# Conditioned channel mixing, top-16 gated low-rank FFN, and residual add

A Trainium2 kernel in Tile, and a series of changes to it. Each change is traced through the code, then its result is given.

The kernel takes the 4,096 rows in eight groups of 512 and computes each group's two 1024-wide products as seven Strassen-Winograd parents, `h` for the first and `o` for the second; later groups split the parents again into seven leaves, all but group 1's first two `h` parents. TensorE accumulates in eight PSUM banks, ScalarE copies banks out, VectorE forms operand sums, routing and gates, and GpSimd gathers the conditioned weights. Under `tc.manual_schedule()` each engine follows the written order, and `hooks` place the side work at "mid", "late" and "end" of each `run`. Leaf weights are staged to DRAM tiles and prefetched on `nc.sync` into a ring of `RING` slots in pool `bp`. At group 1 `second_level` closes the `first_group` pools and opens new ones over their bytes, so a new tile waits for the old tiles beneath it.

## The reference

~~~python
import numpy as np
import jax
import jax.numpy as jnp
def _softmax(x, axis=-1):
    return jax.nn.softmax(x, axis=axis)
def _gelu(x):
    return jax.nn.gelu(x, approximate=True)
def _silu(x):
    return jax.nn.silu(x)
def _sigmoid(x):
    return jax.nn.sigmoid(x)
def _layernorm(x, axis=-1, eps=1e-05):
    m = jnp.mean(x, axis=axis, keepdims=True)
    v = jnp.var(x, axis=axis, keepdims=True)
    return (x - m) / jnp.sqrt(v + eps)
def _scatter_add(tgt, idx, src, axis=0):
    return tgt.at[idx].add(src)
def _segment_sum(src, seg, n):
    return jax.ops.segment_sum(src, seg, n)
kernel_name = 'mk_adaln_ffn_d1_seqx_r4_e95f4a'
def setup_inputs(seed: int=0):
    np.random.seed(seed)
    _w = jnp.asarray
    def _rec_inputs():
        import jax
        import jax.numpy as jnp
        _rk = jax.random.key(seed)
        x = -7.109e-05 + 0.9999 * jax.random.normal(jax.random.fold_in(_rk, 1), (64, 64, 1024), jnp.float32)
        _lenS = 64 - jax.random.randint(jax.random.fold_in(_rk, 7), (64,), 0, max(1, 64 // 4) + 1, jnp.int32)
        _lenS2 = 64 - jax.random.randint(jax.random.fold_in(_rk, 8), (64,), 0, max(1, 64 // 4) + 1, jnp.int32)
        itok_B_0_15 = jax.random.randint(jax.random.fold_in(_rk, 11), (64,), 0, 16, jnp.int32)
        return (x, itok_B_0_15)
    x, itok_B_0_15 = _rec_inputs()
    def _L0_cond_setup():
        import jax, jax.numpy as jnp
        import numpy as np
        B, C, T = (64, 64, 1024)
        S, D = (16, 64)
        key = jax.random.key(seed)
        k1, k2, k3 = jax.random.split(key, 3)
        x = jax.random.normal(k1, (B, C, T), dtype=jnp.float32)
        condition = jax.random.randint(k2, (B,), 0, S, dtype=jnp.int64)
        bound = float(np.sqrt(6.0 / C))
        weights = jax.random.uniform(k3, (S, C, D), dtype=jnp.float32, minval=-bound, maxval=bound)
        return {'x': x, 'condition': condition, 'weights': weights}
    _L0_cond_all = _L0_cond_setup()
    _L0_cond_in = {k: v for k, v in _L0_cond_all.items() if k in ('weights',)}
    del _L0_cond_all
    def _L0_ffn_setup():
        import jax, jax.numpy as jnp
        import numpy as np
        BATCH, SEQ, D = (2, 512, 1024)
        K, TOPK, RANK = (64, 16, 16)
        ALPHA = 32.0
        SCALING = ALPHA / RANK
        key = jax.random.key(seed)
        k1, k2, k3, k4 = jax.random.split(key, 4)
        x = jax.random.normal(k1, (BATCH, SEQ, D), dtype=jnp.float32)
        A = jax.random.normal(k2, (K, RANK, D), dtype=jnp.float32) * 0.02
        B = jax.random.normal(k3, (K, D, RANK), dtype=jnp.float32) * 0.02
        Wr = jax.random.normal(k4, (K, D), dtype=jnp.float32) * 0.02
        return {'x': x, 'A': A, 'B': B, 'Wr': Wr}
    _L0_ffn_all = _L0_ffn_setup()
    _L0_ffn_in = {k: v for k, v in _L0_ffn_all.items() if k in ('A', 'B', 'Wr')}
    del _L0_ffn_all
    return {'x': x, 'itok_B_0_15': itok_B_0_15, 'L0_cond_weights': _L0_cond_in['weights'], 'L0_ffn_A': _L0_ffn_in['A'], 'L0_ffn_B': _L0_ffn_in['B'], 'L0_ffn_Wr': _L0_ffn_in['Wr']}
def reference(x, itok_B_0_15, L0_cond_weights, L0_ffn_A, L0_ffn_B, L0_ffn_Wr):
    import jax
    import jax.numpy as jnp
    def _L0_cond_ref(x, condition, weights):
        import jax, jax.numpy as jnp
        import numpy as np
        B, C, T = (64, 64, 1024)
        S, D = (16, 64)
        W = weights[condition]
        return jnp.einsum('bct,bcd->bdt', x, W)
    def _L0_ffn_ref(x, A, B, Wr):
        import jax, jax.numpy as jnp
        import numpy as np
        BATCH, SEQ, D = (2, 512, 1024)
        K, TOPK, RANK = (64, 16, 16)
        ALPHA = 32.0
        SCALING = ALPHA / RANK
        prefix = x.shape[:-1]
        xf = x.reshape(-1, x.shape[-1])
        N = xf.shape[0]
        scores = xf @ Wr.T
        top_vals, top_idx = jax.lax.top_k(scores, TOPK)
        gates = jax.nn.softmax(top_vals, axis=-1)
        G = jnp.zeros((N, K), xf.dtype).at[jnp.arange(N)[:, None], top_idx].set(gates)
        h = jnp.einsum('nd,krd->nkr', xf, A)
        out = jnp.einsum('nkr,kdr->nd', h * G[:, :, None], B)
        return (out * SCALING).reshape(*prefix, -1)
    x = x + _L0_ffn_ref(_L0_cond_ref(x, itok_B_0_15, L0_cond_weights), L0_ffn_A, L0_ffn_B, L0_ffn_Wr)
    return x
_drawn_inputs = setup_inputs
def setup_inputs(seed=0):
    import zlib
    import numpy as np
    out = dict(_drawn_inputs(seed))
    spreads = {}
    factors = {}
    for name, (base, spread) in spreads.items():
        noise = np.random.default_rng([zlib.crc32(name.encode()), seed]).standard_normal(out[name].shape)
        drawn = base * np.exp(spread * noise) if base else spread * noise
        out[name] = jnp.asarray(drawn.astype(out[name].dtype))
    for name, factor in factors.items():
        out[name] = (out[name] * factor).astype(out[name].dtype)
    return out
~~~

## The kernel

This version passes the check below.

~~~python
from contextlib import ExitStack
import concourse.bass as bass
import concourse.tile as tile
from concourse import mybir
from concourse.bass import ds, ts
from concourse.masks import make_identity
from concourse._compat import with_exitstack
F32 = mybir.dt.float32
I32 = mybir.dt.int32
AF = mybir.ActivationFunctionType
ALU = mybir.AluOpType
PSUM = bass.MemoryType.PSUM
P = 128
BANK = 512
TOPK = 16
SCALING = 2.0
TAKEN = -3.0e38
TPG = 4
CH = 4
HN = TPG * P // 2
HALF = BANK // 2
RING = 13
KC = 16
@with_exitstack
def kernel_body(
    ctx: ExitStack,
    tc: tile.TileContext,
    x: bass.AP,
    x_t: bass.AP,
    cond: bass.AP,
    cw: bass.AP,
    a_t: bass.AP,
    b_t: bass.AP,
    wr_t: bass.AP,
    out: bass.AP,
):
    nc = tc.nc
    N, T = x.shape
    B = cond.shape[1]
    C, D = N // B, cw.shape[1]
    KR = b_t.shape[0] * b_t.shape[3] * b_t.shape[2]
    K = wr_t.shape[1]
    NT = N // P
    NG = NT // TPG
    HT = T // 2
    assert 2 * C == P and C == D and KR == T and HT == BANK == CH * P and TOPK == 16
    assert 2 * K == P and NT % TPG == 0
    const = ctx.enter_context(tc.tile_pool(name="const", bufs=1))
    blocks = ctx.enter_context(tc.tile_pool(name="blocks", bufs=1))
    extra = ctx.enter_context(tc.tile_pool(name="extra", bufs=3))
    xp = ctx.enter_context(tc.tile_pool(name="xp", bufs=1))
    small = ctx.enter_context(tc.tile_pool(name="small", bufs=2))
    acc = ctx.enter_context(tc.tile_pool(name="acc", bufs=8, space=PSUM))
    ctx.enter_context(tc.manual_schedule())
    apool = ctx.enter_context(tc.tile_pool(name="apool", bufs=1, side="right"))
    first_group = ctx.enter_context(ExitStack())
    bpool = first_group.enter_context(tc.tile_pool(name="bpool", bufs=1, side="right"))
    mp0 = first_group.enter_context(tc.tile_pool(name="mp0", bufs=5, side="right"))
    rp0 = first_group.enter_context(tc.tile_pool(name="rp0", bufs=3, side="right"))
    bsum = first_group.enter_context(tc.tile_pool(name="bsum", bufs=4, side="right"))
    def add(o, a, b):
        nc.vector.tensor_tensor(o, a, b, ALU.add)
    def sub(o, a, b):
        nc.vector.tensor_tensor(o, a, b, ALU.subtract)
    xq = {}
    def load_x(g: int, i: int, j: int, queue=nc.sync):
        t = xq[g, i, j] = xp.tile([P, CH, HN], F32, tag=f"x{i}{j}", name=f"x_{g}_{i}{j}")
        queue.dma_start(t, x_t[g, i, j])
    def load_block(name, src, r, c, pool, parts=1):
        t = pool.tile(src.shape[2:], F32, name=name)
        for k in range(parts):
            s = ts(k, CH // parts)
            nc.sync.dma_start(t[:, s, :], src[r, c][:, s, :])
        return t
    cond_b = const.tile([P, B], I32)
    load_x(0, 0, 0, nc.scalar)
    a11 = load_block("a11", a_t, 0, 0, apool, 2)
    nc.scalar.dma_start(cond_b, cond.to_broadcast([P, B]))
    load_x(0, 1, 0)
    a21 = load_block("a21", a_t, 1, 0, apool)
    load_x(0, 0, 1)
    load_x(0, 1, 1)
    a12 = load_block("a12", a_t, 0, 1, apool)
    wr_sb = bpool.tile([P, 2 * CH, K], F32, name="wr_sb")
    nc.sync.dma_start(wr_sb, wr_t.rearrange("(c p) k -> p c k", p=P))
    a22 = load_block("a22", a_t, 1, 1, apool)
    b12 = load_block("b12", b_t, 0, 1, bpool)
    b22 = load_block("b22", b_t, 1, 1, bpool)
    b11 = load_block("b11", b_t, 0, 0, bpool)
    b21 = load_block("b21", b_t, 1, 0, bpool)
    row_i = const.tile([P, 1], I32)
    nc.gpsimd.iota(row_i, [[0, 1]], base=0, channel_multiplier=1)
    row = const.tile([P, 1], F32)
    nc.vector.tensor_copy(row[:C], row_i[:C])
    nc.vector.tensor_scalar(row[C:], row_i[C:], float(C), None, ALU.subtract)
    idx = const.tile([P, NT], I32)
    for j in range(2):
        h = slice(j * C, (j + 1) * C)
        nc.vector.tensor_scalar(
            idx[h],
            cond_b[h].rearrange("p (n j) -> p n j", j=2)[:, :, j],
            float(C),
            row[h],
            ALU.mult,
            ALU.add,
        )
    ident = const.tile([P, P], F32)
    make_identity(nc, ident)
    idle = acc.tile([P, P], F32, tag="acc", name="idle")
    for _ in range(10):
        nc.tensor.matmul(idle, lhsT=ident, rhs=ident, start=True, stop=True)
    two_i = bpool.tile([P, K], F32, name="two_i")
    nc.vector.tensor_tensor(two_i, ident[:, 0:K], ident[:, K:P], ALU.add)
    ws = {}
    def gather(g: int):
        w_st = small.tile([P, TPG, D], F32, tag="w_st", name=f"w_st_{g}")
        for i in range(TPG):
            n = g * TPG + i
            nc.gpsimd.indirect_dma_start(
                out=w_st[:, i, :],
                out_offset=None,
                in_=cw,
                in_offset=bass.IndirectOffsetOnAxis(ap=idx[:, n : n + 1], axis=0),
            )
        ws[g] = w_st
    gather(0)
    hb = {
        (i, j): blocks.tile([P, CH, HN], F32, name=f"hb{i}{j}") for i in range(2) for j in range(2)
    }
    gg = blocks.tile([P, TPG * P], F32, name="gg")
    def scores_t(st):
        g = st["g"]
        s = acc.tile([P, 2, HN], F32, tag="acc", name=f"st_{g}")
        for h in range(2):
            for c in range(2 * CH):
                e = slice((c % 2) * K, (c % 2 + 1) * K)
                nc.tensor.matmul(
                    s[e, h, :],
                    lhsT=wr_sb[:, c, :],
                    rhs=xq[g, c // CH, h][:, c % CH, :],
                    start=(h == 0 and c < 2),
                    stop=(c >= 2 * CH - 2),
                    skip_group_check=True,
                )
        st_sb = bpool.tile([P, 2 * HN], F32, tag="st_sb", name=f"st_sb_{g}")
        nc.scalar.copy(st_sb, s.rearrange("p h n -> p (h n)"))
        st["st"] = st_sb
    def turn(st):
        g = st["g"]
        sp = acc.tile([P, TPG, K], F32, tag="acc", name=f"sp_{g}")
        for i in range(TPG):
            nc.tensor.matmul(
                sp[:, i, :], lhsT=st["st"][:, ts(i, P)], rhs=two_i, start=True, stop=True
            )
        zr = bpool.tile([P, TPG, K], F32, tag="zr", name=f"zr_{g}")
        nc.scalar.copy(zr, sp)
        st["zr"] = zr
    def scores(st):
        g = st["g"]
        sw = acc.tile([P, TPG, K], F32, tag="acc", name=f"sw_{g}")
        for i in range(TPG):
            for j in range(2):
                r = slice(j * C, (j + 1) * C)
                if "zr" in st:
                    nc.tensor.matmul(
                        sw[r, i, :],
                        lhsT=ws[g][r, i, :],
                        rhs=st["zr"][r, i, :],
                        start=True,
                        stop=True,
                    )
                    continue
                for k in range(2):
                    nc.tensor.matmul(
                        sw[r, i, ts(k, K // 2)].rearrange("p (d k) -> p d k", d=2),
                        lhsT=ws[g][r, i, :],
                        rhs=halves(st["z"][i // 2, k])[r, i % 2, :, HALF:],
                        start=True,
                        stop=True,
                    )
        scs = small.tile([P, TPG, K], F32, tag="sc", name=f"sc_{g}", bufs=1)
        nc.scalar.copy(scs, sw)
        st["sc"] = scs
    def route_top(st):
        g, scs = st["g"], st["sc"]
        top = small.tile([P, TPG, 16], F32, tag="tops", name=f"tops_{g}", bufs=1)
        neg = small.tile([P, TPG], F32, tag="negs", name=f"negs_{g}", bufs=1)
        e = small.tile([P, TPG, K], F32, tag="es", name=f"es_{g}", bufs=1)
        total = small.tile([P, TPG], F32, tag="totals", name=f"totals_{g}", bufs=1)
        inv = small.tile([P, TPG], F32, tag="invs", name=f"invs_{g}", bufs=1)
        for i in range(TPG):
            nc.vector.max(top[:, i, 0:8], scs[:, i, :])
        nc.vector.tensor_scalar(neg, top[:, :, 0], -1.0, None, ALU.mult)
        st.update(top=top, neg=neg, e=e, total=total, inv=inv)
    def exps(st, *tiles):
        for i in tiles:
            nc.scalar.activation(
                st["e"][:, i, :],
                st["sc"][:, i, :],
                AF.Exp,
                bias=st["neg"][:, i : i + 1],
                scale=1.0,
            )
    def rest(st, *tiles):
        g, top, e, total, inv = (st[k] for k in ("g", "top", "e", "total", "inv"))
        for i in tiles:
            left = small.tile([P, K], F32, tag="left", name=f"left_{g}_{i}", bufs=1)
            left2 = small.tile([P, K], F32, tag="left2", name=f"left2_{g}_{i}", bufs=1)
            nc.vector.match_replace(
                out=left,
                in_to_replace=top[:, i, 0:8],
                in_values=st["sc"][:, i, :],
                imm_value=TAKEN,
            )
            nc.vector.max(top[:, i, 8:16], left)
            nc.vector.match_replace(
                out=left2, in_to_replace=top[:, i, 8:16], in_values=left, imm_value=TAKEN
            )
            nc.vector.scalar_tensor_tensor(
                e[:, i, :],
                left2,
                TAKEN,
                e[:, i, :],
                ALU.is_le,
                ALU.mult,
                accum_out=total[:, i : i + 1],
            )
            if i + 1 == TPG:
                nc.vector.reciprocal(inv, total)
                nc.vector.tensor_scalar(inv, inv, SCALING, None, ALU.mult)
    def scaled(st):
        st["g2"] = []
        for i in range(TPG):
            g2 = small.tile([P, 2, K], F32, tag=f"g2_{i}", name=f"g2_{st['g']}_{i}", bufs=1)
            nc.scalar.activation(
                g2,
                st["e"][:, i, :].unsqueeze(1).to_broadcast([P, 2, K]),
                AF.Copy,
                scale=st["inv"][:, i : i + 1],
            )
            st["g2"].append(g2)
    def gates(st):
        gp = acc.tile([P, TPG, P], F32, tag="acc", name=f"gp_{st['g']}")
        for i in range(TPG):
            nc.tensor.transpose(gp[:, i, :], st["g2"][i].rearrange("p a k -> p (a k)"), ident)
        nc.scalar.copy(gg.rearrange("p (i n) -> p i n", n=P), gp)
    def halves(m):
        return m.rearrange("p s (d k) -> p s d k", d=2)
    def gated(st, i, j):
        g, z = st["g"], st["z"].pop((i, j))
        zp = [acc.tile([P, CH, 2, D], F32, tag="acc", name=f"zp_{g}_{i}{j}_{b}") for b in range(2)]
        for c in range(CH):
            for s in range(2):
                for b in range(2):
                    r = slice(b * C, (b + 1) * C)
                    for e in range(2):
                        nc.tensor.matmul(
                            zp[b][e * D : (e + 1) * D, c, s, :],
                            lhsT=halves(z)[r, s, c // 2, ds(c % 2 * P + e * D, D)],
                            rhs=ws[g][r, 2 * i + s, :],
                            start=True,
                            stop=True,
                        )
        def tokens(t):
            return t.rearrange("p c (s b d) -> p c s b d", s=2, b=2)
        g_ij = tokens(gg[:, ts(i, HN)].unsqueeze(1).to_broadcast([P, CH, HN]))
        for b in range(2):
            nc.vector.tensor_tensor(
                tokens(hb[j, i])[:, :, :, b, :], zp[b], g_ij[:, :, :, b, :], ALU.mult
            )
    def left_sums(l):
        l11, l12, l21, l22 = l[0, 0], l[1, 0], l[0, 1], l[1, 1]
        ops = {"p1": l11, "p2": l12, "p4": l22}
        def tile_of(p):
            ops[p] = extra.tile([P, CH, HN], F32, tag="ex", name=f"sum_{p}")
            return ops[p]
        def s3():
            sub(l21, l11, l21)
            ops["p7"] = l21
        def s2():
            sub(tile_of("p6"), l22, ops["p7"])
        def s1():
            add(tile_of("p5"), ops["p6"], l11)
        def s4():
            sub(tile_of("p3"), l12, ops["p6"])
        def s1_s2():
            add(tile_of("p5"), l21, l22)
            sub(tile_of("p6"), ops["p5"], l11)
        return ops, {"s1": s1, "s2": s2, "s3": s3, "s4": s4, "s1_s2": s1_s2}
    LEAVES = ("p1", "p2", "p3", "p6", "p4", "p7", "p5")
    STAY = ("p1", "p2", "p3", "p5")
    RAW = ("p1", "p2", "p3")
    ORDER = {
        "h": ("p1", "p2", "p4", "p6", "p7", "p5", "p3"),
        "o": ("p1", "p7", "p4", "p6", "p5", "p2", "p3"),
    }
    FIRST = {
        "h": ("p1", "p2", "p5", "p6", "p7", "p4", "p3"),
        "o": ("p1", "p7", "p6", "p2", "p5", "p4", "p3"),
    }
    WIDTH = {"h": HALF + KC, "o": HALF}
    def quads(t, w):
        return [[t[:, 2 * i : 2 * i + 2, ts(j, w)] for j in range(2)] for i in range(2)]
    leaf_d = {}
    for k in "ho":
        for j in ORDER[k]:
            for p in LEAVES:
                if k == "o" or p not in STAY:
                    leaf_d[k, j, p] = tc.dram_tile([P, 2, WIDTH[k]], F32, name=f"{k}_{j}_{p}")
    for j, (r, c) in {"p1": (0, 0), "p2": (1, 0), "p3": (1, 1)}.items():
        (q11, _), (q21, q22) = quads(b_t[r, c], HALF)
        leaf_d.update({("o", j, "p1"): q11, ("o", j, "p2"): q21, ("o", j, "p3"): q22})
    def leaf_steps(k, j, block, pool, tag="leaf"):
        (q11, q12), (q21, q22) = quads(block, WIDTH[k])
        made = {}
        def staged(name):
            if tag == "z":
                return pool.tile([P, 2, 2 * (HALF + KC)], F32, tag=tag, name=name)[:, :, : WIDTH[k]]
            t = pool.tile([P, 2 * (HALF + KC)], F32, tag=tag, name=name)
            return t[:, : 2 * WIDTH[k]].rearrange("p (c k) -> p c k", c=2)
        def raw():
            for t, p in ((q11, "p1"), (q21, "p2"), (q22, "p3")):
                nc.sync.dma_start(leaf_d[k, j, p], t)
        def step(op_, p, a, b):
            def f():
                made[p] = staged(f"{k}s_{j}_{p}")
                op_(made[p], *(made[v] if isinstance(v, str) else v for v in (a, b)))
                nc.sync.dma_start(leaf_d[k, j, p], made[p])
            return f
        if k == "o":
            steps = [
                step(sub, "p5", q12, q11),
                step(sub, "p6", q22, "p5"),
                step(sub, "p4", q21, "p6"),
                step(sub, "p7", q22, q12),
            ]
            return steps if j in RAW else [raw] + steps
        stay.update({(k, j, "p1"): q11, (k, j, "p2"): q21, (k, j, "p3"): q22, (k, j, "p5"): q12})
        return [
            step(sub, "p7", q22, q12),
            lambda: sub(q12, q12, q11),
            step(sub, "p6", q22, q12),
            step(sub, "p4", q21, "p6"),
        ]
    parents, to_fetch, ring, stay = [], [], [], {}
    def order_of_use():
        for n in range(len(parents) + 1):
            for p in LEAVES:
                m = n - 1 if p in ("p3", "p4") else n
                if 0 <= m < len(parents):
                    par = parents[m]
                    if par["level"] == 2 and (par["kind"] == "o" or p not in STAY):
                        to_fetch.append((par["kind"], par["j"], p))
    def fetch():
        if to_fetch:
            key = to_fetch.pop(0)
            t = pools["bp"].tile([P, 2 * (HALF + KC)], F32, tag="b", name="l{}_{}_{}".format(*key))
            t = t[:, : 2 * WIDTH[key[0]]].rearrange("p (c k) -> p c k", c=2)
            nc.sync.dma_start(t, leaf_d[key])
            ring.append((key, t))
    def weights(k, j, p):
        if (k, j, p) in stay:
            return stay[k, j, p]
        key, t = ring.pop(0)
        assert key == (k, j, p)
        return t
    pools = {"mp": mp0, "rp": rp0}
    def parent(kind, st, j, level, left, whole, done):
        g = st["g"]
        par = {"kind": kind, "g": g, "j": j, "level": level, "done": done}
        width = WIDTH[kind] if g > 1 else HALF
        def begin():
            name = f"m_{g}_{kind}_{j}"
            if g and kind == "h":
                m = pools["zp"].tile([P, 2, 2 * (HALF + KC)], F32, tag="z", name=name)
            else:
                m = pools["mp"].tile([P, 2, BANK], F32, tag="m", name=name)
            v = halves(m)[:, :, :, :width]
            par.update(m=m, v=v, q=[[v[:, i, k, :] for k in range(2)] for i in range(2)])
            par.update(bank={}, val={}, width=width)
        def whole_w(c):
            w = whole[j][:, c, :]
            return w.rearrange("p (d k) -> p d k", d=2)[:, :, :HALF] if kind == "h" else w
        def half(s):
            par["bank"][s] = acc.tile([P, BANK], F32, tag="acc", name=f"{kind}_{g}_{j}_{s}")
            for c in range(CH):
                piece(s, c)
            copy_out(s)
        def copy_out(s):
            b = par["bank"][s].rearrange("p (d k) -> p d k", d=2)
            nc.scalar.copy(par["v"][:, s, :, :], b)
        def piece(s, c):
            nc.tensor.matmul(
                par["bank"][s],
                lhsT=left()[j][:, c, ts(s, P)],
                rhs=whole_w(c),
                start=c == 0,
                stop=c == CH - 1,
                skip_group_check=True,
            )
        def both():
            for s in range(2):
                par["bank"][s] = acc.tile([P, BANK], F32, tag="acc", name=f"{kind}_{g}_{j}_{s}")
            for c in range(CH):
                for s in range(2):
                    piece(s, c)
            for s in range(2):
                copy_out(s)
        def prepare():
            lp = pools["lp"]
            t1, t2, t3, t4 = (
                lp.tile([P, 2, P], F32, tag=n, name=f"l_{n}")
                for n in ("t1", "t2", "t3", "t4")
            )
            (l11, l21), (l12, l22) = quads(left()[j], P)
            add(t1, l21, l22)
            sub(t2, t1, l11)
            sub(t3, l11, l21)
            sub(t4, l12, t2)
            par["leaf"] = dict(p1=l11, p2=l12, p3=t4, p4=l22, p5=t1, p6=t2, p7=t3)
        def mm(bank, p, first):
            w, v = weights(kind, j, p), par["leaf"][p]
            for c in range(2):
                nc.tensor.matmul(
                    bank,
                    lhsT=v[:, c, :],
                    rhs=w[:, c, :width],
                    start=first and c == 0,
                    stop=c == 1,
                    skip_group_check=True,
                )
            if (kind, j, p) not in stay:
                fetch()
        par.update(begin=begin, half=half, both=both, prepare=prepare, mm=mm)
        return par
    def run(par, before, after, hooks):
        two = par and par["level"] == 2
        tail = before and before["level"] == 2
        def bank(n):
            par["bank"][n] = acc.tile(
                [P, par["width"]],
                F32,
                tag="acc",
                name=f"{par['kind']}_{par['g']}_{par['j']}_{n}",
            )
            return par["bank"][n]
        def copied(n):
            lt = pools["lt"].tile(
                [P, HALF + KC], F32, tag=n, name=f"l_{n}", bufs=2 if n == "a" else 1
            )
            par["val"][n] = lt[:, : par["width"]]
            nc.scalar.copy(par["val"][n], par["bank"]["x"])
        def part(pr, i, j, n, v):
            add(pr["q"][i][j], pr["bank"][n], pr["val"][v])
        def third():
            before["mm"](before["bank"]["x"], "p3", False)
            nc.scalar.copy(before["q"][0][1], before["bank"]["x"])
        def fourth():
            before["mm"](before["bank"]["w"], "p4", False)
            part(before, 1, 0, "w", "a")
        if par:
            par["begin"]()
        if two:
            par["mm"](bank("x"), "p1", True)
            copied("r1")
            par["mm"](bank("y"), "p2", True)
            part(par, 0, 0, "y", "r1")
        elif par and hooks["both"]:
            par["both"]()
        elif par:
            par["half"](0)
        if before and not tail:
            before["done"](before["m"], before["v"])
        if tail:
            third()
        if two:
            par["mm"](par["bank"]["x"], "p6", False)
            copied("a")
        if tail:
            fourth()
        for f in hooks["mid"]:
            f()
        if after and after["level"] == 2:
            after["prepare"]()
        for f in hooks["late"]:
            f()
        if two:
            par["mm"](bank("w"), "p7", True)
            par["mm"](par["bank"]["x"], "p5", False)
            copied("b")
            part(par, 1, 1, "w", "b")
        elif par and not hooks["both"]:
            par["half"](1)
        if tail:
            before["done"](before["m"], before["v"])
        for f in hooks["end"]:
            f()
    def finish(par, st):
        o, q = st["os"][0, 1], par["q"]
        for s, k, v in ((0, 0, q[0][0]), (1, 1, q[1][1]), (0, 1, par["val"]["b"]), (1, 0, par["val"]["a"])):
            add(o[:, s, ts(k, HALF)], o[:, s, ts(k, HALF)], v)
        z = acc.tile([P, HALF], F32, tag="acc", name="last_z")
        for s, k, p, b, queue in ((0, 1, "p3", z, nc.sync), (1, 0, "p4", par["bank"]["w"], nc.scalar)):
            par["mm"](b, p, p == "p3")
            add(o[:, s, ts(k, HALF)], b, o[:, s, ts(k, HALF)])
            queue.dma_start(out[ts(st["g"] * TPG + s, P), ts(1, BANK)], o[:, s, :])
    def z_parents(st, order, levels, whole):
        st["z"] = {}
        held, m_, v_ = set(), {}, {}
        def acc_to(a, b):
            add(v_[a], v_[a], v_[b])
        def done(j):
            def f(m, v):
                m_[j], v_[j] = m, v
                held.add(j)
                if j == "p2":
                    acc_to("p2", "p1")
                    st["z"][0, 0] = m
                elif j == "p6":
                    acc_to("p1", "p6")
                elif j == "p3":
                    acc_to("p1", "p3")
                    st["z"][0, 1] = m_["p1"]
                if j == "p7":
                    assert "p6" in held
                    acc_to("p7", "p1")
                if {"p7", "p4"} <= held and (1, 0) not in held:
                    held.add((1, 0))
                    acc_to("p4", "p7")
                    st["z"][1, 0] = m_["p4"]
                if {"p7", "p4", "p5"} <= held and (1, 1) not in held:
                    held.add((1, 1))
                    acc_to("p7", "p5")
                    st["z"][1, 1] = m_["p7"]
                    acc_to("p1", "p5")
            return f
        return [
            parent("h", st, j, n, lambda: st["x_ops"], whole, done(j))
            for j, n in zip(order, levels)
        ]
    def load_res(st, *quarters):
        g = st["g"]
        st.setdefault("os", {})
        for i, j in quarters:
            o = st["os"][i, j] = pools["rp"].tile([P, 2, BANK], F32, tag="o", name=f"o_{g}_{i}{j}")
            nc.sync.dma_start(
                o,
                x[ds((g * TPG + 2 * i) * P, 2 * P), ts(j, BANK)].rearrange("(s p) t -> p s t", p=P),
            )
    def o_parents(st, order, levels, whole):
        g = st["g"]
        m_ = {}
        def into(i, j, t, last=False):
            o = st["os"][i, j]
            add(o, o, t)
            if last:
                nc.sync.dma_start(
                    out[ds((g * TPG + 2 * i) * P, 2 * P), ts(j, BANK)].rearrange(
                        "(s p) t -> p s t", p=P
                    ),
                    o,
                )
        def late():
            if {"p2", "p5", "p4"} <= m_.keys():
                into(0, 1, m_["p5"])
        def done(j):
            def f(m, v):
                m_[j] = m
                if j == "p1":
                    into(0, 0, m)
                elif j == "p2":
                    into(0, 0, m, True)
                    late()
                elif j == "p6":
                    add(m_["p1"], m_["p1"], m)
                    into(1, 0, m_["p1"], {"p7", "p4"} <= m_.keys())
                elif j == "p4":
                    into(1, 0, m, {"p7", "p6"} <= m_.keys())
                    late()
                elif j == "p7":
                    into(1, 1, m)
                    into(1, 0, m, {"p4", "p6"} <= m_.keys())
                elif j == "p5":
                    assert {"p6", "p7"} <= m_.keys()
                    add(m, m, m_["p1"])
                    into(1, 1, m, True)
                    late()
                else:
                    into(0, 1, m, True)
            return f
        return [
            parent("o", st, j, n, lambda: st["h_ops"], whole, done(j))
            for j, n in zip(order, levels)
        ]
    at2 = apool.tile([P, CH, 2 * (HALF + KC)], F32, name="at2")
    at3 = apool.tile([P, CH, 2 * (HALF + KC)], F32, name="at3")
    at4 = apool.tile([P, CH, 2 * (HALF + KC)], F32, name="at4")
    ar = {"p1": a11, "p2": a21, "p3": a22, "p4": at4, "p5": a12, "p6": at2, "p7": at3}
    bt2 = bpool.tile([P, CH, BANK], F32, name="bt2")
    bt3 = bpool.tile([P, CH, BANK], F32, name="bt3")
    br = {"p1": b11, "p2": b21, "p3": b22, "p4": b21, "p5": b12, "p6": bt2, "p7": bt3}
    sts = [{"g": g} for g in range(NG)]
    for k, g in (
        [("h", 0), ("o", 0), ("h", 1)]
        + [(k, n) for g in range(2, NG) for k, n in (("h", g), ("o", g - 1))]
        + [("o", NG - 1)]
    ):
        st = sts[g]
        order = (ORDER if g else FIRST)[k]
        st[k] = len(parents)
        if k == "h":
            lv = {0: (1,) * 7, 1: (1, 1, 2, 2, 2, 2, 2)}.get(g, (2,) * 7)
            parents += z_parents(st, order, lv, ar)
        else:
            parents += o_parents(st, order, (2,) * 7 if g else (1,) * 7, br)
    order_of_use()
    hooks = [{"mid": [], "late": [], "end": [], "both": False} for _ in parents + [None]]
    hooks[0]["both"] = True
    def at(n, when, f, *args):
        hooks[n][when].append(lambda: f(*args))
    def x_operands(st):
        l = {(i, j): xq[st["g"], i, j] for i in range(2) for j in range(2)}
        st["x_ops"], st["x_sums"] = left_sums(l)
    def h_operands(st):
        st["h_ops"], st["h_sums"] = left_sums(hb)
    def sums(st, which, *steps):
        for s in steps:
            st[which][s]()
    def a_sums(which):
        t1, t2, t3, t4 = a12, at2, at3, at4
        if which == 1:
            sub(t1, a12, a11)
        elif which == 2:
            sub(t2, a22, t1)
        elif which == 3:
            sub(t3, t2, a11)
        else:
            sub(t4, a21, t2)
    def b_sums(which):
        if which == 1:
            sub(b12, b12, b11)
        elif which == 2:
            sub(bt2, b22, b12)
        elif which == 3:
            sub(bt3, bt2, b11)
        else:
            sub(b21, b21, bt2)
    def steps_of(lst, n):
        for _ in range(n):
            if lst:
                lst.pop(0)()
    b_steps = [
        f for j in ("p2", "p1", "p3", "p5", "p6", "p7", "p4") for f in leaf_steps("o", j, br[j], bsum)
    ]
    a_steps = [f for j in ("p5", "p6", "p7", "p4", "p3") for f in leaf_steps("h", j, ar[j], bsum)]
    late_steps = []
    def a_leaf(j):
        late_steps.extend(leaf_steps("h", j, ar[j], pools["zp"], "z"))
    def second_level():
        first_group.close()
        for n, b in (("bp", RING), ("lp", 2), ("lt", 2), ("zp", 6), ("mp", 3), ("rp", 4)):
            pools[n] = ctx.enter_context(tc.tile_pool(name=n, bufs=b, reuse_waits="tile"))
    def fetches(n):
        for _ in range(n):
            fetch()
    st, nxt = sts[0], sts[1]
    h, o = st["h"], st["o"]
    x_operands(st)
    a_sums(1)
    sums(st, "x_sums", "s1_s2")
    a_sums(2)
    at(h + 1, "mid", a_sums, 3)
    at(h + 1, "end", scores_t, st)
    at(h + 1, "end", sums, st, "x_sums", "s3")
    at(h + 2, "mid", turn, st)
    at(h + 2, "mid", a_sums, 4)
    at(h + 2, "end", scores, st)
    at(h + 3, "mid", route_top, st)
    at(h + 3, "mid", sums, st, "x_sums", "s4")
    at(h + 3, "end", exps, st, 0, 1, 2, 3)
    at(h + 4, "mid", rest, st, 0, 1, 2, 3)
    at(h + 4, "end", scaled, st)
    at(h + 4, "end", b_sums, 1)
    at(h + 5, "mid", gates, st)
    at(h + 5, "mid", gated, st, 0, 0)
    at(h + 5, "end", b_sums, 2)
    at(h + 6, "mid", b_sums, 3)
    at(h + 6, "end", h_operands, st)
    at(o, "mid", gated, st, 1, 0)
    at(o, "mid", sums, st, "h_sums", "s3")
    at(o, "end", gated, st, 1, 1)
    at(o, "end", sums, st, "h_sums", "s2")
    at(o + 1, "mid", gated, st, 0, 1)
    at(o + 2, "mid", sums, st, "h_sums", "s1")
    at(o + 3, "mid", sums, st, "h_sums", "s4")
    at(o + 4, "mid", b_sums, 4)
    for k, n in ((h + 4, 2), (h + 5, 5), (h + 6, 1), (o + 1, 4), (o + 3, 4), (o + 5, 4)):
        at(k, "end", steps_of, a_steps, n)
    for k, n in ((h + 6, 4), (o, 1), (o + 1, 3), (o + 2, 6), (o + 3, 3), (o + 4, 5), (o + 5, 2)):
        at(k, "end", steps_of, b_steps, n)
    at(o + 6, "mid", steps_of, b_steps, 5)
    at(o + 6, "end", steps_of, b_steps, 99)
    at(h + 1, "mid", gather, 1)
    for i, j in ((0, 0), (1, 0), (0, 1), (1, 1)):
        at(o, "end", load_x, 1, i, j)
    at(o + 2, "mid", x_operands, nxt)
    at(o + 2, "mid", scores_t, nxt)
    at(o + 3, "mid", turn, nxt)
    at(o + 3, "end", sums, nxt, "x_sums", "s3")
    at(o + 4, "mid", scores, nxt)
    at(o + 4, "end", route_top, nxt)
    at(o + 5, "mid", exps, nxt, 0, 1)
    at(o + 5, "end", exps, nxt, 2, 3)
    at(o + 6, "late", rest, nxt, 0)
    st = nxt
    h, o = st["h"], st["o"]
    at(h + 0, "mid", fetches, 5)
    at(h + 0, "end", fetches, 5)
    at(h + 1, "end", fetches, RING - 10)
    for n in range(3):
        at(h + n, "late", rest, st, n + 1)
    at(h + 3, "mid", scaled, st)
    at(h + 3, "end", gates, st)
    at(h + 6, "mid", gated, st, 0, 0)
    at(h + 6, "mid", gated, st, 1, 0)
    at(h + 8, "mid", gated, st, 1, 1)
    at(h + 8, "mid", gated, st, 0, 1)
    at(h + 1, "mid", a_leaf, "p1")
    at(h + 2, "mid", a_leaf, "p2")
    for n in (1, 2):
        at(h + n, "mid" if n == 1 else "late", steps_of, late_steps, 2)
        at(h + n, "end", steps_of, late_steps, 2)
    for st in sts[2:]:
        n = st["h"] + 7
        last = st["g"] + 1 == NG
        at(n + 1, "mid", scores, st)
        at(n + 1, "late", route_top, st)
        at(n + 2, "mid", exps, st, 0, 1)
        at(n + 2, "end", exps, st, 2, 3)
        slots = (2, 3, 3, 4) if last else (3, 5, 6, 7)
        for i in range(TPG):
            at(n + slots[i], "late" if i == (1 if last else 3) else "end", rest, st, i)
        at(n + (5 if last else 8), "mid", scaled, st)
        at(n + (5 if last else 8), "late", gates, st)
        m = n + (5 if last else 8)
        at(m, "end", gated, st, 0, 0)
        at(m, "end", gated, st, 1, 0)
        m = n + (7 if last else 9)
        at(m, "mid", gated, st, 1, 1)
        at(m, "mid", gated, st, 0, 1)
    QUARTERS = ((1, 0), (1, 1), (0, 0), (0, 1))
    for st in sts:
        g, h, o = st["g"], st["h"], st["o"]
        if not g:
            at(h + 2, "mid", load_res, st, (0, 0), (1, 1), (1, 0))
            at(o + 5, "mid", load_res, st, (0, 1))
        else:
            if g > 1:
                at(h - 1, "mid", x_operands, st)
                at(h + 1, "mid" if g == 2 else "late", sums, st, "x_sums", "s3")
            at(h + 1, "end", sums, st, "x_sums", "s2")
            at(h + 2, "end", sums, st, "x_sums", "s1")
            at(h + 3, "end", sums, st, "x_sums", "s4")
            at(o - 2, "end", h_operands, st)
            at(o - 1, "end", sums, st, "h_sums", "s3")
            at(o + 0, "end", sums, st, "h_sums", "s2")
            at(o + 1, "end", sums, st, "h_sums", "s1")
            at(o + 3, "late", sums, st, "h_sums", "s4")
            for k, q in enumerate(QUARTERS):
                at(o - 2 + k if g + 1 == NG else o - 4, "mid", load_res, st, q)
            if g + 1 < NG:
                at(h + 3, "mid", gather, g + 1)
                at(h + 3, "end", load_x, g + 1, 0, 0)
                at(h + 4, "end", load_x, g + 1, 1, 0)
                at(h + 5, "mid", load_x, g + 1, 1, 1)
                at(h + 6, "mid", load_x, g + 1, 0, 1)
    for n, par in enumerate(parents):
        if n == sts[1]["h"]:
            second_level()
        after = parents[n + 1] if n + 1 < len(parents) else None
        run(par, parents[n - 1] if n else None, after, hooks[n])
    finish(parents[-1], sts[-1])
_OUT = (64, 64, 1024)
def kernel(x, itok_B_0_15, L0_cond_weights, L0_ffn_A, L0_ffn_B, L0_ffn_Wr):
    import numpy as np
    import concourse.bacc as bacc
    from concourse.bass_utils import run_bass_kernel_spmd
    B, C, T = x.shape
    K, R, _ = L0_ffn_A.shape
    rows = np.asarray(x).reshape(B * C, T)
    def in_blocks(*ts_):
        parts = [t.reshape(2, CH, P, 2, 2, -1).transpose(0, 3, 2, 1, 4, 5) for t in ts_]
        return np.concatenate(parts, -1).reshape(2, 2, P, CH, -1)
    laid = {
        "x": rows,
        "x_t": rows.reshape(-1, 2, HN, 2, CH, P).transpose(0, 3, 1, 5, 4, 2),
        "cond": np.asarray(itok_B_0_15).reshape(1, B),
        "cw": np.asarray(L0_cond_weights).reshape(-1, L0_cond_weights.shape[2]),
        "a_t": in_blocks(
            np.asarray(L0_ffn_A).transpose(2, 1, 0).reshape(T, R * K), np.asarray(L0_ffn_Wr).T
        ),
        "b_t": in_blocks(np.asarray(L0_ffn_B).transpose(2, 0, 1).reshape(R * K, T)),
        "wr_t": np.asarray(L0_ffn_Wr).T,
    }
    nc = bacc.Bacc("TRN2", target_bir_lowering=False, num_devices=1)
    arrays, args = {}, []
    for name, a in laid.items():
        a = np.ascontiguousarray(a)
        arrays[f"in_{name}_dram"] = a
        args.append(
            nc.dram_tensor(
                f"in_{name}_dram", a.shape, mybir.dt.from_np(a.dtype), kind="ExternalInput"
            ).ap()
        )
    out = nc.dram_tensor("out_dram", (B * C, T), F32, kind="ExternalOutput").ap()
    with tile.TileContext(nc) as tc:
        kernel_body(tc, *args, out)
    r = run_bass_kernel_spmd(nc, [arrays], core_ids=[0])
    return r.results[0]["out_dram"].reshape(_OUT)
~~~

## The check

Each version is built for the chip and then run in the instruction-level simulator with its race detector on. The run must end, and the outputs must be finite and agree with the reference within bounds. A version can fail by a data race (a PSUM bank conflict among them), a semaphore race, a deadlock, NaN or inf, wrong values, a read of memory that it has not written, or a refusal by the build. The simulator fills memory that was never written with NaN and refuses most reads of bytes that still belong to an earlier tile. Tile gives a tile its slot at its first write; tiles of one tag take their slots in the order in which the code first writes them, while other ready work may be reordered; a deadlock over slots is found when the kernel is built.

## Change 1, to the kernel above

~~~diff
--- before.py
+++ after.py
@@ -491,7 +491,7 @@
             part(par, 1, 1, "w", "b")
         elif par and not hooks["both"]:
             par["half"](1)
-        if tail:
+        if before:
             before["done"](before["m"], before["v"])
         for f in hooks["end"]:
             f()
~~~

The change makes `run` call `before["done"]` at its end for every preceding parent, where it called it there only for a level-2 one, and leaves the earlier call under `if before and not tail` in place. Two things are to be checked: whether each parent's product enters `acc_to` and `into` exactly once, and whether every `m` and `o` tile that `done` touches still holds its slot at that point.

For a level-1 `before`, `tail` is false, so `done` runs ahead of the "mid" hooks and again ahead of the "end" hooks. `acc_to("p2", "p1")` and `into(0, 0, m)` then add twice. Those wrong sums need a run to show; slots are settled earlier, at the build.

In run 14, group 1's first, `before` is group 0's `o` parent `p3`. Each `into(0, 1, m, True)` ends in an `nc.sync` store of `o_0_01`, and between the stores stand the five "mid" `fetches`. `bp` starts under 1 KiB below `bsum` (4 × 2,176 bytes), which `rp0` follows. The fifth `b` tile ends at byte 10,880, inside the first `o` slot, which `o_0_01` took from `o_0_00`. That fetch waits for the second store, queued behind it.

`nc.sync` stops. The three `a11` leaves never leave; with `m` of `p1`, `p2` and `p4` they hold six `z` slots, and VectorE stops at `a21`'s `p7`. `gated` at `h + 8` is never reached, so two `w_st` slots stay held and `gather(3)` waits.

Verdict: it deadlocks.

Result: the version deadlocked.

~~~text
DeadlockException: Deadlock detected!
Tile w_st_3_1634 (needed by I-1637, InstDMACopy from kernel.py::119) is waiting for a slot of tag 'w_st' of pool 'small' (bufs=2); all of that tag's slots are held by w_st_1_267, w_st_2_1147.
Tile hs_p2_p7_1092 (needed by I-1093, InstTensorTensor from kernel.py::64) is waiting for a slot of tag 'z' of pool 'zp' (bufs=6); all of that tag's slots are held by hs_p1_p4_1054, hs_p1_p6_1051, hs_p1_p7_1021, m_1_h_p1_971, m_1_h_p2_1014, m_1_h_p4_1059.
If the tiles on a line above must be live at the same time, raise bufs= for their tag or give some of them another tag.
  line 816, in kernel: with tile.TileContext(nc) as tc:
~~~

## Change 2, to the kernel above

~~~diff
--- before.py
+++ after.py
@@ -409,7 +409,7 @@
         def prepare():
             lp = pools["lp"]
             t1, t2, t3, t4 = (
-                lp.tile([P, 2, P], F32, tag=n, name=f"l_{n}")
+                lp.tile([P, 2, P], F32, tag=n, name=f"l_{n}", bufs=1 if n == "t2" else 2)
                 for n in ("t1", "t2", "t3", "t4")
             )
             (l11, l21), (l12, l22) = quads(left()[j], P)
~~~

The change gives the tag `t2` in pool `lp` one buffer and leaves `t1`, `t3` and `t4` with two. Two things are to be checked: whether a parent's `p6` matmuls, which read `t2`, are issued before `prepare` for the next parent writes `t2`, and whether `sub(t4, l12, t2)` has its operand before that slot is written again.

In `run`, `par["mm"](par["bank"]["x"], "p6", False)` stands under `if two:` ahead of the "mid" hooks, and `after["prepare"]()` stands behind them. The leaf `p6` is `t2`, so its two matmuls are the only TensorE readers of that tile. The next write of the slot is `sub(t2, t1, l11)` in that later `prepare`. It waits for matmuls already issued, which need only leaf weights fetched earlier and the bank `x` of the same run. No wait points forward, so one slot cannot block.

The other reader is `sub(t4, l12, t2)`, two lines below the write in the same `prepare`, on the same VectorE queue. The slot is released only after both this subtraction and the `p6` matmuls, and the next `prepare` comes a whole parent later.

`t1`, `t3` and `t4` serve `p5`, `p7` and `p3`, which are issued after the next `prepare`; they still have two slots each. Every operand is therefore read before its bytes change.

Verdict: it passes the check.

Result: the version passed the check.

## Change 3, on top of change 2

~~~diff
--- before.py
+++ after.py
@@ -50,13 +50,13 @@
     extra = ctx.enter_context(tc.tile_pool(name="extra", bufs=3))
     xp = ctx.enter_context(tc.tile_pool(name="xp", bufs=1))
     small = ctx.enter_context(tc.tile_pool(name="small", bufs=2))
+    rp = ctx.enter_context(tc.tile_pool(name="rp", bufs=3))
     acc = ctx.enter_context(tc.tile_pool(name="acc", bufs=8, space=PSUM))
     ctx.enter_context(tc.manual_schedule())
     apool = ctx.enter_context(tc.tile_pool(name="apool", bufs=1, side="right"))
     first_group = ctx.enter_context(ExitStack())
     bpool = first_group.enter_context(tc.tile_pool(name="bpool", bufs=1, side="right"))
     mp0 = first_group.enter_context(tc.tile_pool(name="mp0", bufs=5, side="right"))
-    rp0 = first_group.enter_context(tc.tile_pool(name="rp0", bufs=3, side="right"))
     bsum = first_group.enter_context(tc.tile_pool(name="bsum", bufs=4, side="right"))
     def add(o, a, b):
         nc.vector.tensor_tensor(o, a, b, ALU.add)
@@ -310,13 +310,11 @@
     for j, (r, c) in {"p1": (0, 0), "p2": (1, 0), "p3": (1, 1)}.items():
         (q11, _), (q21, q22) = quads(b_t[r, c], HALF)
         leaf_d.update({("o", j, "p1"): q11, ("o", j, "p2"): q21, ("o", j, "p3"): q22})
-    def leaf_steps(k, j, block, pool, tag="leaf"):
+    def leaf_steps(k, j, block, pool):
         (q11, q12), (q21, q22) = quads(block, WIDTH[k])
         made = {}
         def staged(name):
-            if tag == "z":
-                return pool.tile([P, 2, 2 * (HALF + KC)], F32, tag=tag, name=name)[:, :, : WIDTH[k]]
-            t = pool.tile([P, 2 * (HALF + KC)], F32, tag=tag, name=name)
+            t = pool.tile([P, 2 * (HALF + KC)], F32, tag="leaf", name=name)
             return t[:, : 2 * WIDTH[k]].rearrange("p (c k) -> p c k", c=2)
         def raw():
             for t, p in ((q11, "p1"), (q21, "p2"), (q22, "p3")):
@@ -364,7 +362,7 @@
         key, t = ring.pop(0)
         assert key == (k, j, p)
         return t
-    pools = {"mp": mp0, "rp": rp0}
+    pools = {"mp": mp0}
     def parent(kind, st, j, level, left, whole, done):
         g = st["g"]
         par = {"kind": kind, "g": g, "j": j, "level": level, "done": done}
@@ -469,8 +467,6 @@
             par["both"]()
         elif par:
             par["half"](0)
-        if before and not tail:
-            before["done"](before["m"], before["v"])
         if tail:
             third()
         if two:
@@ -491,7 +487,7 @@
             part(par, 1, 1, "w", "b")
         elif par and not hooks["both"]:
             par["half"](1)
-        if tail:
+        if before:
             before["done"](before["m"], before["v"])
         for f in hooks["end"]:
             f()
@@ -542,7 +538,7 @@
         g = st["g"]
         st.setdefault("os", {})
         for i, j in quarters:
-            o = st["os"][i, j] = pools["rp"].tile([P, 2, BANK], F32, tag="o", name=f"o_{g}_{i}{j}")
+            o = st["os"][i, j] = rp.tile([P, 2, BANK], F32, tag="o", name=f"o_{g}_{i}{j}")
             nc.sync.dma_start(
                 o,
                 x[ds((g * TPG + 2 * i) * P, 2 * P), ts(j, BANK)].rearrange("(s p) t -> p s t", p=P),
@@ -655,10 +651,10 @@
     a_steps = [f for j in ("p5", "p6", "p7", "p4", "p3") for f in leaf_steps("h", j, ar[j], bsum)]
     late_steps = []
     def a_leaf(j):
-        late_steps.extend(leaf_steps("h", j, ar[j], pools["zp"], "z"))
+        late_steps.extend(leaf_steps("h", j, ar[j], pools["al"]))
     def second_level():
         first_group.close()
-        for n, b in (("bp", RING), ("lp", 2), ("lt", 2), ("zp", 6), ("mp", 3), ("rp", 4)):
+        for n, b in (("bp", RING), ("lp", 2), ("lt", 2), ("zp", 6), ("mp", 3), ("al", 2)):
             pools[n] = ctx.enter_context(tc.tile_pool(name=n, bufs=b, reuse_waits="tile"))
     def fetches(n):
         for _ in range(n):
@@ -716,7 +712,7 @@
     h, o = st["h"], st["o"]
     at(h + 0, "mid", fetches, 5)
     at(h + 0, "end", fetches, 5)
-    at(h + 1, "end", fetches, RING - 10)
+    at(h + 1, "mid", fetches, RING - 10)
     for n in range(3):
         at(h + n, "late", rest, st, n + 1)
     at(h + 3, "mid", scaled, st)
@@ -725,11 +721,10 @@
     at(h + 6, "mid", gated, st, 1, 0)
     at(h + 8, "mid", gated, st, 1, 1)
     at(h + 8, "mid", gated, st, 0, 1)
-    at(h + 1, "mid", a_leaf, "p1")
-    at(h + 2, "mid", a_leaf, "p2")
-    for n in (1, 2):
-        at(h + n, "mid" if n == 1 else "late", steps_of, late_steps, 2)
-        at(h + n, "end", steps_of, late_steps, 2)
+    at(h + 2, "end", a_leaf, "p1")
+    at(h + 3, "mid", a_leaf, "p2")
+    for n in range(8):
+        at(h + 3 + n // 2, ("late", "end")[n % 2], steps_of, late_steps, 1)
     for st in sts[2:]:
         n = st["h"] + 7
         last = st["g"] + 1 == NG
@@ -737,9 +732,8 @@
         at(n + 1, "late", route_top, st)
         at(n + 2, "mid", exps, st, 0, 1)
         at(n + 2, "end", exps, st, 2, 3)
-        slots = (2, 3, 3, 4) if last else (3, 5, 6, 7)
         for i in range(TPG):
-            at(n + slots[i], "late" if i == (1 if last else 3) else "end", rest, st, i)
+            at(n + (3 + i // 2 if last else 4 + i), ("late", "end")[last and i % 2], rest, st, i)
         at(n + (5 if last else 8), "mid", scaled, st)
         at(n + (5 if last else 8), "late", gates, st)
         m = n + (5 if last else 8)
@@ -748,12 +742,10 @@
         m = n + (7 if last else 9)
         at(m, "mid", gated, st, 1, 1)
         at(m, "mid", gated, st, 0, 1)
-    QUARTERS = ((1, 0), (1, 1), (0, 0), (0, 1))
     for st in sts:
         g, h, o = st["g"], st["h"], st["o"]
         if not g:
-            at(h + 2, "mid", load_res, st, (0, 0), (1, 1), (1, 0))
-            at(o + 5, "mid", load_res, st, (0, 1))
+            at(h + 2, "mid", load_res, st, (0, 0), (1, 0), (1, 1))
         else:
             if g > 1:
                 at(h - 1, "mid", x_operands, st)
@@ -765,15 +757,15 @@
             at(o - 1, "end", sums, st, "h_sums", "s3")
             at(o + 0, "end", sums, st, "h_sums", "s2")
             at(o + 1, "end", sums, st, "h_sums", "s1")
-            at(o + 3, "late", sums, st, "h_sums", "s4")
-            for k, q in enumerate(QUARTERS):
-                at(o - 2 + k if g + 1 == NG else o - 4, "mid", load_res, st, q)
+            at(o + 2, "end", sums, st, "h_sums", "s4")
+            at(o - 4, "mid", load_res, st, (0, 0), (1, 0), (1, 1))
             if g + 1 < NG:
                 at(h + 3, "mid", gather, g + 1)
                 at(h + 3, "end", load_x, g + 1, 0, 0)
                 at(h + 4, "end", load_x, g + 1, 1, 0)
                 at(h + 5, "mid", load_x, g + 1, 1, 1)
                 at(h + 6, "mid", load_x, g + 1, 0, 1)
+        at(o + 5, "mid", load_res, st, (0, 1))
     for n, par in enumerate(parents):
         if n == sts[1]["h"]:
             second_level()
~~~

The change moves residual tiles to a three-slot `rp`, stages late leaves in a two-slot `al`, runs every `done` at the end of `run`, and reschedules `a_leaf`, `fetches`, `load_res`, `rest` and `s4`. Two things are to be checked: whether every `leaf_d` tile is written before `fetch` reads it, and whether three `o` slots suffice for the order of `load_res` calls around the last two groups.

`order_of_use` lists fourteen leaves before `("h", "p1", "p6")`. Thirteen are fetched up front and run 16 consumes two, so its second `fetch()` asks for that leaf. Its step is the third of `late_steps`, now at `h + 4` "late", run 18. The fetch reads DRAM that nothing has written. That fault shows only when the kernel runs; slots are settled before, at the build.

`rp` has three `o` slots. The `o` parents of groups 6 and 7 are adjacent, starting at 98 and 105. Group 6 loads three quarters at run 94. Group 7 loads at `o - 4`, run 101 "mid". By then only `done` of `p1` and `p7` have run; the first quarter to get its last `into` is (1, 0), with `p6`, at the end of run 102.

So the load of `o_7_00` waits for a slot on `nc.sync`, and the store that would release `o_6_10` is issued behind it on `nc.sync`. The Trainium skill's DMA page puts semaphore waits on the issuing sequencer. The store never leaves, and the circle closes.

Verdict: it deadlocks.

Result: the version deadlocked.

~~~text
DeadlockException: Deadlock detected!
Tile o_7_00_6614 (needed by I-6615, InstDMACopy from kernel.py::542) is waiting for a slot of tag 'o' of pool 'rp' (bufs=3); all of that tag's slots are held by o_6_00_6235, o_6_10_6237, o_6_11_6239.
If the tiles on a line above must be live at the same time, raise bufs= for their tag or give some of them another tag.
  line 808, in kernel: with tile.TileContext(nc) as tc:
~~~

## Change 4, to the kernel above

~~~diff
--- before.py
+++ after.py
@@ -19,7 +19,7 @@
 CH = 4
 HN = TPG * P // 2
 HALF = BANK // 2
-RING = 13
+RING = 11
 KC = 16
 @with_exitstack
 def kernel_body(
@@ -737,9 +737,8 @@
         at(n + 1, "late", route_top, st)
         at(n + 2, "mid", exps, st, 0, 1)
         at(n + 2, "end", exps, st, 2, 3)
-        slots = (2, 3, 3, 4) if last else (3, 5, 6, 7)
         for i in range(TPG):
-            at(n + slots[i], "late" if i == (1 if last else 3) else "end", rest, st, i)
+            at(n + (3 + i // 2 if last else 4 + i), ("late", "end")[last and i % 2], rest, st, i)
         at(n + (5 if last else 8), "mid", scaled, st)
         at(n + (5 if last else 8), "late", gates, st)
         m = n + (5 if last else 8)
@@ -765,7 +764,7 @@
             at(o - 1, "end", sums, st, "h_sums", "s3")
             at(o + 0, "end", sums, st, "h_sums", "s2")
             at(o + 1, "end", sums, st, "h_sums", "s1")
-            at(o + 3, "late", sums, st, "h_sums", "s4")
+            at(o + 2, "end", sums, st, "h_sums", "s4")
             for k, q in enumerate(QUARTERS):
                 at(o - 2 + k if g + 1 == NG else o - 4, "mid", load_res, st, q)
             if g + 1 < NG:
~~~

The change cuts `RING` from 13 to 11, moves the `rest` calls of groups 2 onward to other hooks, and runs `h_sums` step `s4` at `o + 2` "end". Two things are to be checked: whether the `ring` order still matches what `weights` expects with eleven `bp` slots, and whether an `ex` slot of `extra` is released before `s4` writes `p3`.

`order_of_use` lists leaves per parent as `p1`, `p2`, `p3`, `p6`, `p4`, `p7`, `p5`, with `p3` and `p4` taken from the preceding parent. `run` issues `mm` in that order: `third` before `p6`, `fourth` before `p7`. `RING` sets only the `bp` count and `RING - 10`, so 5 + 5 + 1 = 11 leaves are primed. Each later `fetch()` follows the two matmuls that free a slot, and the keys match at any depth.

The `ex` tiles ahead of group 1 to 6's `h_sums` are the next group's `p6`, `p5` and `p3` of `x_sums`, parents `o - 4`, `o - 2` and `o - 1`. `fourth` reads each for the last time one run later, the last in run `o`. For group 7 they belong to group 6, last read in runs 102, 103 and 105, its own `o`. At `o + 2` "end" the third of these slots, which `s4` takes, is free.

The `rest` calls start after `exps` at `n + 2` and finish at `n + 7`, or `n + 4` in the last group, before `scaled` at `n + 8` or `n + 5`.

Verdict: it passes the check.

Result: the version passed the check.

## Change 5, on top of change 4

~~~diff
--- before.py
+++ after.py
@@ -310,13 +310,11 @@
     for j, (r, c) in {"p1": (0, 0), "p2": (1, 0), "p3": (1, 1)}.items():
         (q11, _), (q21, q22) = quads(b_t[r, c], HALF)
         leaf_d.update({("o", j, "p1"): q11, ("o", j, "p2"): q21, ("o", j, "p3"): q22})
-    def leaf_steps(k, j, block, pool, tag="leaf"):
+    def leaf_steps(k, j, block, pool):
         (q11, q12), (q21, q22) = quads(block, WIDTH[k])
         made = {}
         def staged(name):
-            if tag == "z":
-                return pool.tile([P, 2, 2 * (HALF + KC)], F32, tag=tag, name=name)[:, :, : WIDTH[k]]
-            t = pool.tile([P, 2 * (HALF + KC)], F32, tag=tag, name=name)
+            t = pool.tile([P, 2 * (HALF + KC)], F32, tag="leaf", name=name)
             return t[:, : 2 * WIDTH[k]].rearrange("p (c k) -> p c k", c=2)
         def raw():
             for t, p in ((q11, "p1"), (q21, "p2"), (q22, "p3")):
@@ -655,10 +653,10 @@
     a_steps = [f for j in ("p5", "p6", "p7", "p4", "p3") for f in leaf_steps("h", j, ar[j], bsum)]
     late_steps = []
     def a_leaf(j):
-        late_steps.extend(leaf_steps("h", j, ar[j], pools["zp"], "z"))
+        late_steps.extend(leaf_steps("h", j, ar[j], pools["al"]))
     def second_level():
         first_group.close()
-        for n, b in (("bp", RING), ("lp", 2), ("lt", 2), ("zp", 6), ("mp", 3), ("rp", 4)):
+        for n, b in (("bp", RING), ("lp", 2), ("lt", 2), ("zp", 6), ("mp", 3), ("rp", 4), ("al", 2)):
             pools[n] = ctx.enter_context(tc.tile_pool(name=n, bufs=b, reuse_waits="tile"))
     def fetches(n):
         for _ in range(n):
@@ -716,7 +714,7 @@
     h, o = st["h"], st["o"]
     at(h + 0, "mid", fetches, 5)
     at(h + 0, "end", fetches, 5)
-    at(h + 1, "end", fetches, RING - 10)
+    at(h + 1, "mid", fetches, RING - 10)
     for n in range(3):
         at(h + n, "late", rest, st, n + 1)
     at(h + 3, "mid", scaled, st)
~~~

The change stages the late leaves of `a11` and `a21` in a new two-slot pool `al` instead of `zp`, and moves the last initial `fetches` to `h + 1` "mid". Two things are to be checked: whether `made["p6"]` keeps its `al` slot until the `p4` step has read it, and whether `al` fits in SBUF beside the other `second_level` pools.

`late_steps` for `a11` are `p7` and a subtraction at `h + 1` "mid", then `p6` and `p4` at its "end". In `al`, `p7` and `p6` take the two slots. `p4` needs a third tile while its own subtraction reads `made["p6"]`, so only `p7` can give way. Its sole reader is its `nc.sync` store, issued at "mid" behind eleven fetches that wait only on `first_group` work issued before them. `made["p6"]` is released after both its store and the `p4` subtraction, and the `a21` leaves continue through the same two slots.

Per partition, eleven `b` tiles take 23,936 bytes, `lp` 8,192, `lt` 4,352, `zp` 26,112, `mp` 12,288, `rp` 16,384 and `al` 4,352: 95,616 together. `first_group.close()` frees 54,528 for `bpool`, 20,480 for `mp0`, 12,288 for `rp0` and 8,704 for `bsum`: 96,000. The pools fit.

The moved `fetches` call reads leaf 11, `("h", "p5", "p7")`, whose `a_steps` store was issued in group 0.

Verdict: it passes the check.

Result: the version passed the check.

## Change 6, to the kernel above

~~~diff
--- before.py
+++ after.py
@@ -737,9 +737,8 @@
         at(n + 1, "late", route_top, st)
         at(n + 2, "mid", exps, st, 0, 1)
         at(n + 2, "end", exps, st, 2, 3)
-        slots = (2, 3, 3, 4) if last else (3, 5, 6, 7)
         for i in range(TPG):
-            at(n + slots[i], "late" if i == (1 if last else 3) else "end", rest, st, i)
+            at(n + (3 + i // 2 if last else 4 + i), ("late", "end")[last and i % 2], rest, st, i)
         at(n + (5 if last else 8), "mid", scaled, st)
         at(n + (5 if last else 8), "late", gates, st)
         m = n + (5 if last else 8)
~~~

The change moves the `rest` calls of groups 2 onward to "late" hooks of four successive parents, or, in the last group, to "late" and "end" hooks of two. Two things are to be checked: whether each `rest` follows the `exps` call that writes its slice of `e`, and whether the fourth `rest` has written `inv` before `scaled` reads it in every group.

For groups 2 to 6 `last` is False, so `("late", "end")[last and i % 2]` selects "late" and the four calls fall at `n + 4` to `n + 7`. For group 7 they fall at `n + 3` "late" and "end", then `n + 4` "late" and "end". `exps` writes slices 0 and 1 of `e` at `n + 2` "mid", and 2 and 3 at `n + 2` "end". Every `rest` is in a later run than the slice it multiplies, and `route_top` has filled `top[:, i, 0:8]` at `n + 1`.

`inv` is written when `i + 1 == TPG`, in the fourth call. That is `n + 7` "late" against `scaled` at `n + 8` "mid", and `n + 4` "end" against `n + 5` "mid" in the last group. `scaled` runs on ScalarE and waits for the VectorE write it reads.

`sc` and `es` have one buffer each. The next group refills them at its own `n + 1` and `n + 2`, fourteen runs after this group's, when `rest` and `scaled` are finished. No slice is overwritten early.

Verdict: it passes the check.

Result: the version passed the check.
